# A change to a kernel

A Trainium2 kernel in raw Bass. Each change is traced through the code before it is run; then its result is given, and at the end why.

## The inputs

The reference program's inputs, by name, type and shape:

~~~text
x: float32 [32, 512, 56, 56]
L0_conv_w_lh: float32 [128, 1, 3]
L0_conv_b_lh: float32 [128]
L0_conv_w_sh: float32 [128, 1, 5]
L0_conv_b_sh: float32 [128]
L0_conv_w_mh: float32 [128, 1, 7]
L0_conv_b_mh: float32 [128]
L0_conv_w_gh: float32 [128, 1, 9]
L0_conv_b_gh: float32 [128]
L0_conv_w_lw: float32 [128, 1, 3]
L0_conv_b_lw: float32 [128]
L0_conv_w_sw: float32 [128, 1, 5]
L0_conv_b_sw: float32 [128]
L0_conv_w_mw: float32 [128, 1, 7]
L0_conv_b_mw: float32 [128]
L0_conv_w_gw: float32 [128, 1, 9]
L0_conv_b_gw: float32 [128]
L0_conv_gn_h_g: float32 [512]
L0_conv_gn_h_b: float32 [512]
L0_conv_gn_w_g: float32 [512]
L0_conv_gn_w_b: float32 [512]
L0_conv_gn_g: float32 [512]
L0_conv_gn_b: float32 [512]
L0_conv_wq: float32 [512]
L0_conv_wk: float32 [512]
L0_conv_wv: float32 [512]
L1_conv_w: float32 [16, 64, 64]
L1_conv_b: float32 [16, 64]
~~~

## The kernel

This version passes the check below. Parts that the changes do not touch are left out, as marked.

~~~python
import numpy as np
from contextlib import ExitStack
import concourse.bass as bass
from concourse import mybir
F32 = mybir.dt.float32
BF16 = mybir.dt.bfloat16
ALU = mybir.AluOpType
ACT = mybir.ActivationFunctionType
AX = mybir.AxisListType
B, C, H, W = 32, 512, 56, 56
P = 128
T = C // P
HW = H * W
KS = (3, 5, 7, 9)
NTAPS = sum(KS)
PADW = 64
PAD = 4
WIN = 7
NW = H // WIN
L = NW * NW
HEADS, HD = 16, 32
HPT = P // HD
WS, SHIFT = 8, 4
KINDS = 4
INTERIOR, SIDES, ENDS, CORNERS = range(KINDS)
COLS = 6
UNITS = COLS + 2
IN = H - 2 * SHIFT
NB3 = 3 * P
XT_SLOTS = 3
XP_BANKS = 2
Y_BANKS = 2
GROUP = 16
EPS = 1e-5
def block_positions(kind):
    out = []
    for w in range(2 if kind != CORNERS else 1):
        if kind == INTERIOR:
            out += [(w, r * WS + c) for r in range(WS) for c in range(WS)]
        elif kind == SIDES:
            out += [(2 * w + side, r * WS + SHIFT * (1 - side) + c)
                    for r in range(WS) for side in range(2) for c in range(SHIFT)]
        elif kind == ENDS:
            out += [(2 * w + end, (SHIFT * (1 - end) + r) * WS + c)
                    for end in range(2) for r in range(SHIFT) for c in range(WS)]
        else:
            out += [(2 * end + side, (SHIFT * (1 - end) + r) * WS + SHIFT * (1 - side) + c)
                    for end in range(2) for r in range(SHIFT) for side in range(2) for c in range(SHIFT)]
    return out
def build(nc, x, w_conv, b_conv, gam, wk, wv, w_win, b_win, ident_d, gmean_d, heads_d, out):
    with ExitStack() as ctx:
        def sb(name, shape, dt=F32):
            return ctx.enter_context(nc.sbuf_tensor(name, shape, dt))
        def pb(name):
            return ctx.enter_context(nc.psum_tensor(name, [P, 512], F32))
        def sem(name):
            return ctx.enter_context(nc.semaphore(name))
        ident = sb("ident", [P, P])
        gmean = sb("gmean", [P, P])
# ... lines 60 to 76 left out
        ynt = spare[0:L, 0:C]
        yj = spare[:, C:C + T * L]
        xt = sb("xt", [P, XT_SLOTS, 4 * P])
        rs = sb("rs", [P, 2, T, H])
        chs = sb("chs", [P, T])
        nm1 = sb("nm1", [P, T])
# ... lines 83 to 89 left out
        hv = sb("hv", [P, 4, 8])
        rh = sb("rh", [P, 8])
# ... lines 92 to 95 left out
        ym = sb("ym", [P, 2])
# ... lines 97 to 99 left out
        at = sb("at", [P, T, HD])
        mx = sb("mx", [P, T])
        ee = sb("ee", [P, 2, T, HD])
        ss = sb("ss", [P, 2, T])
        rd = sb("rd", [P, T])
        oo = sb("oo", [P, T])
# ... lines 106 to 109 left out
        sq2 = sb("sq2", [P, T])
        ve2 = sb("ve2", [P, T])
        r2 = sb("r2", [P, T])
        nmr2 = sb("nmr2", [P, T])
        p_xt = [pb(f"p_xt{i}") for i in range(XP_BANKS)]
        p_y = [pb(f"p_y{i}") for i in range(Y_BANKS)]
        p_col = [pb(f"p_col{i}") for i in range(2)]
        p_front, p_back = pb("p_front"), pb("p_back")
        p_ynt = p_xt[0][0:L, :]
        p_gram, p_vb = p_xt[1][:, 0:P], p_xt[1][:, P:2 * P]
        p_m1, p_v1, p_fm, p_ym = p_front[:, 0:4], p_front[:, 8:12], p_front[:, 16:32], p_front[:, 32:34]
        p_m2, p_v2 = p_back[:, 0:4], p_back[:, 8:12]
        consts_in, wwin_in, b_in = sem("consts_in"), sem("wwin_in"), sem("b_in")
        psum_clear, zeros_set, consts_set = sem("psum_clear"), sem("zeros_set"), sem("consts_set")
        split = sem("split")
        x_in = [sem(f"x_in{t}") for t in range(T)]
        out_done = [sem(f"out_done{t}") for t in range(T)]
        rowsum_done, colsum_ready, colsum_read, chsum_done = (
            sem("rowsum_done"), sem("colsum_ready"), sem("colsum_read"), sem("chsum_done"))
        m1_ready, nm1_done, sq1_done, v1_ready, ve1_done, r1_done = (
            sem("m1_ready"), sem("nm1_done"), sem("sq1_done"), sem("v1_ready"), sem("ve1_done"), sem("r1_done"))
        centred, tap_done, f_done, fstat_done = sem("centred"), sem("tap_done"), sem("f_done"), sem("fstat_done")
        fm_ready, fm_done, vh_done, rh_done, hb_done, th_done, gate_done = (
            sem("fm_ready"), sem("fm_done"), sem("vh_done"), sem("rh_done"), sem("hb_done"), sem("th_done"),
            sem("gate_done"))
        u_done, wmax_done, wgate_done, y_done, v_done = (
            sem("u_done"), sem("wmax_done"), sem("wgate_done"), sem("y_done"), sem("v_done"))
        ystat_done, ym_ready, ym_done, yvar_done, ry_done, yn_done = (
            sem("ystat_done"), sem("ym_ready"), sem("ym_done"), sem("yvar_done"), sem("ry_done"), sem("yn_done"))
        ynt_ready, ynt_done, gram_ready, att_done, exp_done, tc_done, ca_done, x1_done = (
            sem("ynt_ready"), sem("ynt_done"), sem("gram_ready"), sem("att_done"), sem("exp_done"), sem("tc_done"),
            sem("ca_done"), sem("x1_done"))
        m2_ready, nm2_done, sq2_done, v2_ready, ve2_done, r2_done, nmr2_done, xn_done = (
            sem("m2_ready"), sem("nm2_done"), sem("sq2_done"), sem("v2_ready"), sem("ve2_done"), sem("r2_done"),
            sem("nmr2_done"), sem("xn_done"))
        passed_pool, passed_pe = sem("passed_pool"), sem("passed_pe")
        gv, yq, rdone = sem("gate_var_step"), sem("pooled_norm_step"), sem("recip_done")
        xt_ready, xt_copied, mix_ready, added = sem("xt_ready"), sem("xt_copied"), sem("mix_ready"), sem("added")
        block = ctx.enter_context(nc.Block())
        TAPS2 = 2 * NTAPS
        ATT = 7
        XN = 6
        F3 = 4
        HB = 3
        BACK = UNITS * T
        def freed(n, k, places):
            return (n - 1) * BACK + (k - places + 1 if k >= places else 0)
        def wait(eng, s, value):
            if not (isinstance(value, int) and value <= 0):
                eng.wait_ge(s, value)
        def image(ap):
            return ap.rearrange("p (h w) -> p h w", w=W)
        def kind_of(j):
            return INTERIOR if j < COLS else (SIDES if j == COLS else ENDS)
# ... lines 164 to 202 left out
            def step(n, par, load):
                for t in range(T):
                    sp.wait_ge(added, (n - 1) * BACK + UNITS * (t + 1))
                    sp.dma_start(out[n - 1, t * P:(t + 1) * P, :], xs[:, 1 - par, t, :]).then_inc(out_done[t], 16)
                    if load and t > 0:
                        load_next(n, par, t - 1)
                if load:
                    load_next(n, par, T - 1)
# ... lines 211 to 220 left out
        def _(pool):
# ... lines 222 to 225 left out
            pool.memset(ones_h[:, :], 1.0 / (P * H))
            pool.memset(ones_l[:, :], 1.0).then_inc(zeros_set, 1)
            def rsqrt(dst, src, k):
                return nc.gpsimd.tensor_tensor(dst, src, mhalf[:, 0:k], ALU.pow)
            def normalise(n, par, t):
                c = slice(t, t + 1)
                pool.wait_ge(ve2_done, (n - 1) * T + t + 1)
                rsqrt(r2[:, c], ve2[:, c], 1).then_inc(r2_done, 1)
                pool.wait_ge(r2_done, (n - 1) * T + t + 1)
                nc.gpsimd.tensor_tensor(nmr2[:, c], nm2[:, c], r2[:, c], ALU.mult).then_inc(nmr2_done, 1)
                pool.wait_ge(nmr2_done, (n - 1) * T + t + 1)
                pool.sem_inc(passed_pool, 1)
                blocks = ub[:, t, :]
                forms = ([blocks[:, 0:COLS * NB3].rearrange("p (k h c) -> p k h c", k=COLS, c=WS)]
                         + sides_in(blocks[:, COLS * NB3:]) + ends_in(blocks[:, (COLS + 1) * NB3:]))
                for src, dst in zip(image_pieces(xs[:, 1 - par, t, :]), forms):
                    nc.gpsimd.tensor_scalar(dst, src, r2[:, c], nmr2[:, c], ALU.mult, ALU.add).then_inc(xn_done, 1)
            def step(n, par, front, back, ahead):
                if back:
                    for t in range(T - 1):
                        normalise(n, par, t)
                if front:
                    pool.wait_ge(ve1_done, n + 1)
                    rsqrt(r1[:, :], ve1[:, :], T).then_inc(r1_done, 1)
                if back:
                    normalise(n, par, T - 1)
                if not front:
                    return
                pool.wait_ge(vh_done, n + 1)
                rsqrt(rh[:, :], hv[:, 2, :], 8).then_inc(rh_done, 1)
                for t in range(T):
                    if t == T - 1:
                        pool.wait_ge(yvar_done, n + 1)
                        rsqrt(ry[:, :], yv[:, 1:2], 1).then_inc(ry_done, 1)
                    pool.wait_ge(wmax_done, n * T + t + 1)
                    m = image(ub[:, t, :])
                    g = th[:, 0, t, :].unsqueeze(2).broadcast_to([P, H, W])
                    nc.gpsimd.tensor_tensor(m, m, g, ALU.mult).then_inc(v_done, 1)
# ... lines 264 to 272 left out
        def _(act):
            def evac(n, *units):
                for k in units:
                    wait(act, mix_ready, freed(n, k, XT_SLOTS))
                    act.wait_ge(xt_ready, (n - 1) * BACK + k + 1)
                    w = 4 * P if k % UNITS == UNITS - 1 else NB3
                    nc.scalar.activation(xt[:, k % XT_SLOTS, 0:w], p_xt[k % XP_BANKS][:, 0:w], ACT.Copy)\
                      .then_inc(xt_copied, 1)
            def square1(n, par, t):
                act.wait_ge(x_in[t], (n + 1) * 16)
                nc.scalar.activation(junk, xs[:, par, t, :], ACT.Square, bias=nm1[:, t:t + 1],
                                     accum_out=sq1[:, t:t + 1]).then_inc(sq1_done, 1)
            def square2(n, par, t):
                act.wait_ge(m2_ready, (n - 1) * T + t + 1)
                nc.scalar.activation(nm2[:, t:t + 1], p_m2[:, t:t + 1], ACT.Copy, scale=-1.0).then_inc(nm2_done, 1)
                act.wait_ge(nm2_done, (n - 1) * T + t + 1)
                nc.scalar.activation(junk, xs[:, 1 - par, t, :], ACT.Square, bias=nm2[:, t:t + 1],
                                     accum_out=sq2[:, t:t + 1]).then_inc(sq2_done, 1)
            def var2(n, t):
                act.wait_ge(v2_ready, (n - 1) * T + t + 1)
                nc.scalar.activation(ve2[:, t:t + 1], p_v2[:, t:t + 1], ACT.Identity, bias=eps_s[:, :])\
                    .then_inc(ve2_done, 1)
            def step(n, par, front, back, ahead):
                if front:
                    act.wait_ge(m1_ready, n + 1)
                    nc.scalar.activation(nm1[:, :], p_m1, ACT.Copy, scale=-1.0).then_inc(nm1_done, 1)
                    act.wait_ge(nm1_done, n + 1)
                for order in ((1, 0), (2, 0), (2, 1), (1, 1), (2, 2), (2, 3), (1, 2), (1, 3)):
                    which, t = order
                    if which == 1 and front:
                        if t == 0 or not back:
                            wait(act, sq1_done, n * T + t)
                        else:
                            act.wait_ge(sq2_done, (n - 1) * T + (2 if t == 1 else T))
                            act.wait_ge(sq1_done, n * T + t)
                        square1(n, par, t)
                    if which == 2 and back:
                        if front:
                            act.wait_ge(sq1_done, n * T + (1 if t < 2 else 2))
                        else:
                            act.wait_ge(sq1_done, n * T)
                        wait(act, sq2_done, (n - 1) * T + t)
                        square2(n, par, t)
                    if back:
                        if order == (2, 1):
                            var2(n, 0)
                        if order == (2, 2):
                            var2(n, 1)
                            evac(n, 0)
                        if order == (2, 3):
                            var2(n, 2)
                            var2(n, 3)
                            evac(n, 1)
                        if order == (1, 2):
                            evac(n, 2, 3)
                        if order == (1, 3):
                            evac(n, 4)
                if front:
                    act.wait_ge(v1_ready, n + 1)
                    nc.scalar.activation(ve1[:, :], p_v1, ACT.Identity, bias=eps_s[:, :]).then_inc(ve1_done, 1)
                if back:
                    evac(n, 5, 6, 7)
                if front:
                    act.wait_ge(fm_ready, n + 1)
                    nc.scalar.activation(fm[:, :], p_fm, ACT.Copy).then_inc(fm_done, 1)
                if back:
                    evac(n, 8, 9)
                if front:
                    act.wait_ge(hb_done, HB * (n + 1))
                    for d in range(2):
                        for t in range(T):
                            k = d * T + t
                            nc.scalar.activation(th[:, d, t, :], ff[:, 0, d, t, :], ACT.Tanh,
                                                 scale=hv[:, 1, k:k + 1], bias=hv[:, 3, k:k + 1]).then_inc(th_done, 1)
                if back:
                    evac(n, *range(10, BACK))
                if front:
                    act.wait_ge(ym_ready, n + 1)
                    nc.scalar.activation(ym[:, :], p_ym, ACT.Copy, scale=float(P * H) / (C * L)).then_inc(ym_done, 1)
                    act.wait_ge(ynt_ready, n + 1)
                    nc.scalar.activation(ynt, p_ynt, ACT.Copy).then_inc(ynt_done, 1)
                    act.wait_ge(att_done, ATT * n + 3)
                    nc.scalar.activation(ee[:, 0, :, :], at[:, :, :], ACT.Exp).then_inc(exp_done, 1)
                    act.wait_ge(att_done, ATT * n + 7)
                    nc.scalar.activation(tc[:, :], oo[:, :], ACT.Tanh, scale=0.5).then_inc(tc_done, 1)
            act.wait_ge(zeros_set, 1)
            act.wait_ge(psum_clear, 1)
            step(0, 0, True, False, True)
            step(1, 1, True, True, True)
            with act.Fori(0, (B - 4) // 2) as it:
                step(it * 2 + 2, 0, True, True, True)
                step(it * 2 + 3, 1, True, True, True)
            step(B - 2, 0, True, True, True)
            step(B - 1, 1, True, True, False)
            step(B, 0, False, True, False)
        @block.tensor
        def _(pe):
            pe.wait_ge(psum_clear, 1)
            pe.wait_ge(zeros_set, 1)
            pe.wait_ge(consts_in, 16 * 13)
            pe.wait_ge(consts_set, 1)
            def colsum(n, par, t):
                pe.wait_ge(x_in[t], (n + 1) * 16)
                wait(pe, colsum_read, n * T + t - 1)
                v = xs[:, par, t, :].rearrange("p (g f) -> p g f", f=4 * W)
                for g in range(H // 4):
                    mm = pe.matmul(p_col[t % 2][:, 0:4 * W], ident[:, :], v[:, g, :],
                                   start=(g == 0), stop=(g == H // 4 - 1))
                mm.then_inc(colsum_ready, 1)
            def group_mean(n):
                pe.wait_ge(chsum_done, n + 1)
                pe.matmul(p_m1, gmean[:, :], chs[:, :], start=True, stop=True).then_inc(m1_ready, 1)
            def mean(n, t):
                pe.wait_ge(x1_done, (n - 1) * T + t + 1)
                wait(pe, nm2_done, (n - 1) * T + t)
                wait(pe, ve2_done, (n - 1) * T + t - 1 if t else (n - 1) * T)
                pe.matmul(p_m2[:, t:t + 1], gmean[:, :], s2[:, t:t + 1], start=True, stop=True).then_inc(m2_ready, 1)
            def var(n, t):
                pe.wait_ge(sq2_done, (n - 1) * T + t + 1)
                pe.wait_ge(nm2_done, (n - 1) * T + min(t + 2, T))
                wait(pe, ve2_done, (n - 1) * T + t)
                pe.matmul(p_v2[:, t:t + 1], gmean[:, :], sq2[:, t:t + 1], start=True, stop=True).then_inc(v2_ready, 1)
            def turn(n, k):
                t, j = divmod(k, UNITS)
                if j == 0:
                    pe.wait_ge(xn_done, (n - 1) * XN * T + XN * t + 1)
                if j >= COLS:
                    pe.wait_ge(xn_done, (n - 1) * XN * T + XN * t + (2 if j == COLS else XN))
                wait(pe, xt_copied, freed(n, k, XP_BANKS))
                if k < 2:
                    wait(pe, att_done, ATT * (n - 1) + 4)
                ps = p_xt[k % XP_BANKS]
                for b in range(3):
                    mm = pe.transpose(ps[:, b * P:(b + 1) * P], ub[:, t, j * NB3 + b * P:j * NB3 + (b + 1) * P],
                                      ident[:, :])
                if j == UNITS - 1:
                    mm = pe.transpose(ps[0:64, 3 * P:4 * P], ub[:, t, HW - 64:HW], ident[:, :])
                mm.then_inc(xt_ready, 1)
            def mix(n, k):
                t, j = divmod(k, UNITS)
                kind = kind_of(j)
                s = k % XT_SLOTS
                ps = p_y[k % Y_BANKS]
                wait(pe, added, freed(n, k, Y_BANKS))
                rhs = bpat[:, kind, :].unsqueeze(1).broadcast_to([P, 3, P])
                pe.matmul(ps[:, 0:NB3], heads[:, t, :], rhs, start=True, stop=False, skip_group_check=True)
                if j == UNITS - 1:
                    pe.matmul(ps[:, NB3:NB3 + 64], heads[:, t, :], bpat[:, CORNERS, 0:64], start=False, stop=False,
                              skip_group_check=True)
                pe.wait_ge(xt_copied, (n - 1) * BACK + k + 1)
                nb = 4 if j == UNITS - 1 else 3
                for b in range(nb):
                    for q in range(HPT):
                        rows = slice(HD * q, HD * (q + 1))
                        cols = slice(b * P + HD * q, b * P + HD * (q + 1))
                        if b == 3:
                            o, xb, wb = ps[rows, NB3:NB3 + 64], xt[0:64, s, cols], wcor[:, t * HPT + q, :]
                        else:
                            o, xb, wb = ps[rows, b * P:(b + 1) * P], xt[:, s, cols], wwin[:, kind, t * HPT + q, :]
                        mm = pe.matmul(o, xb, wb, start=False, stop=(b == nb - 1), skip_group_check=True,
                                       tile_position=(0, HD * q))
                mm.then_inc(mix_ready, 1)
            def step(n, par, front, back, ahead):
                if back:
                    mean(n, 0)
                    mean(n, 1)
                    var(n, 0)
                    mean(n, 2)
                    var(n, 1)
                    mean(n, 3)
                    turn(n, 0)
                    var(n, 2)
                    turn(n, 1)
                    var(n, 3)
                for k in range(BACK):
                    if back:
                        if 0 < k < BACK - 1:
                            turn(n, k + 1)
                        mix(n, k)
                    if front and k == 3:
                        pe.wait_ge(sq1_done, (n + 1) * T)
                        pe.matmul(p_v1, gmean[:, :], sq1[:, :], start=True, stop=True).then_inc(v1_ready, 1)
                    if front and k == 6:
                        pe.wait_ge(fstat_done, n + 1)
                        pe.matmul(p_fm, ones_h[:, :], fs[:, :], start=True, stop=True).then_inc(fm_ready, 1)
                if not front:
                    return
                if ahead:
                    colsum(n + 1, 1 - par, 0)
                    colsum(n + 1, 1 - par, 1)
                pe.wait_ge(ystat_done, n + 1)
                pe.matmul(p_ym, ones_h[:, :], ys[:, :], start=True, stop=True).then_inc(ym_ready, 1)
                if ahead:
                    colsum(n + 1, 1 - par, 2)
                wait(pe, xt_copied, n * BACK)
                pe.wait_ge(yn_done, T * (n + 1))
                pe.sem_inc(passed_pe, 1)
                for t in range(T):
                    mm = pe.transpose(p_ynt[:, t * P:(t + 1) * P], y[:, t, :], ident[:, :])
                mm.then_inc(ynt_ready, 1)
                pe.wait_ge(ynt_done, n + 1)
                pe.sem_inc(passed_pe, 1)
                for t in range(T):
                    for q in range(HPT):
                        rows = slice(HD * q, HD * (q + 1))
                        cols = slice(t * P + HD * q, t * P + HD * (q + 1))
                        pe.matmul(p_gram[rows, HD * t:HD * (t + 1)], ynt[:, cols], ynt[:, cols],
                                  start=True, stop=True, tile_position=(0, HD * q))
                for q in range(HPT):
                    rows = slice(HD * q, HD * (q + 1))
                    v = ynt.rearrange("p (t q c) -> p t q c", t=T, q=HPT)[:, :, q, :]
                    mm = pe.matmul(p_vb[rows, :], ones_l[:, :], v, start=True, stop=True, tile_position=(0, HD * q))
                mm.then_inc(gram_ready, 1)
                if ahead:
                    colsum(n + 1, 1 - par, 3)
                    group_mean(n + 1)
            for t in range(T):
                colsum(0, 0, t)
            group_mean(0)
            step(0, 0, True, False, True)
            pe.wait_ge(wwin_in, 32)
            step(1, 1, True, True, True)
            with pe.Fori(0, (B - 4) // 2) as it:
                step(it * 2 + 2, 0, True, True, True)
                step(it * 2 + 3, 1, True, True, True)
            step(B - 2, 0, True, True, True)
            step(B - 1, 1, True, True, False)
            step(B, 0, False, True, False)
        @block.vector
        def _(dve):
            v = nc.vector
            for ps in p_xt + p_y + p_col + [p_front, p_back]:
                last = v.memset(ps[:, :], 0.0)
            last.then_inc(psum_clear, 1)
            dve.wait_ge(zeros_set, 1)
            dve.wait_ge(b_in, 16 * 4)
            v.memset(bpat[:, :, :], 0.0).then_inc(split, 1)
            v.tensor_copy(heads[:, :, :].rearrange("p t c -> p (t c)"), ub[:, 1, 0:T * P])
# ... lines 511 to 529 left out
            def bcast(ap, w):
                return ap.unsqueeze(2).broadcast_to([P, ap.shape[1], w])
            def add_units(n, par, *units):
                for k in units:
                    t, j = divmod(k, UNITS)
                    ps = p_y[k % Y_BANKS]
                    dve.wait_ge(mix_ready, (n - 1) * BACK + k + 1)
                    if j < COLS:
                        m = image(xs[:, 1 - par, t, :])[:, SHIFT:SHIFT + IN, SHIFT + WS * j:SHIFT + WS * (j + 1)]
                        pairs = [(m, ps[:, 0:NB3].rearrange("p (h c) -> p h c", c=WS))]
                    else:
                        im = image_pieces(xs[:, 1 - par, t, :])
                        pairs = zip(im[1:2], sides_in(ps)) if j == COLS else zip(im[2:], ends_in(ps))
                    for m, product in pairs:
                        ins = v.tensor_tensor(m, product, m, ALU.add)
                    ins.then_inc(added, 1)
            def rowsum(n, par, t):
                dve.wait_ge(x_in[t], (n + 1) * 16)
                v.tensor_reduce(rs[:, 0, t, :], image(xs[:, par, t, :]), AX.X, ALU.add).then_inc(rowsum_done, 1)
            def colsum_read_out(n, t):
                dve.wait_ge(colsum_ready, n * T + t + 1)
                v.tensor_reduce(rs[:, 1, t, :], p_col[t % 2][:, 0:4 * W].rearrange("p (f w) -> p w f", w=W),
                                AX.X, ALU.add).then_inc(colsum_read, 1)
            def channel_sums(n):
                dve.wait_ge(rowsum_done, (n + 1) * T)
                v.tensor_reduce(chs[:, :], rs[:, 0, :, :], AX.X, ALU.add).then_inc(chsum_done, 1)
            def convs(n, par, back):
                dve.wait_ge(nm1_done, n + 1)
                dve.wait_ge(colsum_read, (n + 1) * T)
                for d in range(2):
                    v.scalar_tensor_tensor(xp[:, d, :, PAD:PAD + H], bcast(nm1[:, :], H), float(H), rs[:, d, :, :],
                                           ALU.mult, ALU.add).then_inc(centred, 1)
                dve.wait_ge(centred, 2 * (n + 1))
                count, last = 0, {}
                for tap in range(max(KS)):
                    for d in range(2):
                        for t in range(T):
                            if tap >= KS[t]:
                                continue
                            src = xp[:, d, t, PAD + tap - KS[t] // 2:PAD + tap - KS[t] // 2 + H]
                            wi = sum(KS[:t]) + tap
                            dst = ff[:, 0, d, t, :]
                            if tap == 0:
                                ins = v.tensor_scalar(dst, src, wc[:, d, wi:wi + 1], None, ALU.mult)
                            else:
                                dve.wait_ge(tap_done, TAPS2 * n + last[d, t])
                                ins = v.scalar_tensor_tensor(dst, src, wc[:, d, wi:wi + 1], dst, ALU.mult, ALU.add)
                            ins.then_inc(tap_done, 1)
                            count += 1
                            last[d, t] = count
                    if back and tap in (2, 4, 6):
                        add_units(n, par, tap // 2 - 1)
                assert count == TAPS2
            def conv_stats(n):
                dve.wait_ge(r1_done, n + 1)
                dve.wait_ge(tap_done, TAPS2 * (n + 1))
                for d in range(2):
                    v.scalar_tensor_tensor(ff[:, 0, d, :, :], ff[:, 0, d, :, :], 1.0 / H, bcast(r1[:, :], H),
                                           ALU.mult, ALU.mult).then_inc(f_done, 1)
                dve.wait_ge(f_done, F3 * n + 2)
                f = ff[:, 0, :, :, :].rearrange("p d t h -> p (d t) h")
                v.tensor_tensor(f, f, bcast(bc[:, :, :].rearrange("p d t -> p (d t)"), H), ALU.add).then_inc(f_done, 1)
                dve.wait_ge(f_done, F3 * n + 3)
                v.tensor_tensor(ff[:, 1, :, :, :], ff[:, 0, :, :, :], ff[:, 0, :, :, :], ALU.mult).then_inc(f_done, 1)
                dve.wait_ge(f_done, F3 * (n + 1))
                v.tensor_reduce(fs[:, :], ff[:, :, :, :, :].rearrange("p a d t h -> p (a d t) h"), AX.X, ALU.add)\
                 .then_inc(fstat_done, 1)
            def gate_var(n):
                dve.wait_ge(fm_done, n + 1)
                v.tensor_tensor(hv[:, 0, :], fm[:, 0:8], fm[:, 0:8], ALU.mult).then_inc(gv, 1)
                dve.wait_ge(gv, 2 * n + 1)
                v.tensor_tensor(hv[:, 0, :], fm[:, 8:16], hv[:, 0, :], ALU.subtract).then_inc(gv, 1)
                dve.wait_ge(gv, 2 * n + 2)
                v.tensor_scalar(hv[:, 2, :], hv[:, 0, :], 0.0, EPS, ALU.max, ALU.add).then_inc(vh_done, 1)
            def gate_affine(n):
                dve.wait_ge(rh_done, n + 1)
                v.tensor_tensor(hv[:, 1, :], rh[:, :], gmb[:, 0:2, :].rearrange("p a t -> p (a t)"), ALU.mult)\
                 .then_inc(hb_done, 1)
                dve.wait_ge(hb_done, HB * n + 1)
                v.tensor_tensor(hv[:, 3, :], fm[:, 0:8], hv[:, 1, :], ALU.mult).then_inc(hb_done, 1)
                dve.wait_ge(hb_done, HB * n + 2)
                v.tensor_tensor(hv[:, 3, :], gmb[:, 2:4, :].rearrange("p a t -> p (a t)"), hv[:, 3, :],
                                ALU.subtract).then_inc(hb_done, 1)
            def gates(n):
                dve.wait_ge(th_done, 2 * T * (n + 1))
                v.scalar_tensor_tensor(th[:, 0, :, :], th[:, 0, :, :], 1.0, bcast(r1[:, :], H), ALU.add, ALU.mult)\
                 .then_inc(gate_done, 1)
                v.tensor_scalar(th[:, 1, :, :], th[:, 1, :, :], 0.25, 0.25, ALU.mult, ALU.add).then_inc(gate_done, 1)
            def gate_columns(n, par, t, between, after):
                if t == 0:
                    dve.wait_ge(gate_done, 2 * (n + 1))
                if not (isinstance(n, int) and n == 0):
                    dve.wait_ge(xt_ready, (n - 1) * BACK + UNITS * (t + 1))
                m = image(ub[:, t, :])
                g = th[:, 1, t, :].unsqueeze(1).broadcast_to([P, H, W])
                v.scalar_tensor_tensor(m, image(xs[:, par, t, :]), nm1[:, t:t + 1], g, ALU.add, ALU.mult)\
                 .then_inc(u_done, 1)
                add_units(n, par, *between)
                dve.wait_ge(u_done, n * T + t + 1)
                q = pm[:, :]
                wait(dve, y_done, n * T + t)
                v.tensor_reduce(q, ub[:, t, :].rearrange("p (k w) -> p k w", w=WIN), AX.X, ALU.max)\
                 .then_inc(wmax_done, 1)
                add_units(n, par, *after)
                dve.wait_ge(wmax_done, n * T + t + 1)
                q3 = q.rearrange("p (h k) -> p h k", k=NW)
                v.tensor_tensor(q3, q3, bcast(th[:, 0, t, :], NW), ALU.mult).then_inc(wgate_done, 1)
                dve.wait_ge(wgate_done, n * T + t + 1)
                v.tensor_reduce(y[:, t, :], q.rearrange("p (a r k) -> p a k r", r=WIN, k=NW), AX.X, ALU.max)\
                 .then_inc(y_done, 1)
            def pooled_sums(n):
                dve.wait_ge(y_done, T * (n + 1))
                yf = y[:, :, :].rearrange("p t l -> p (t l)")
                v.tensor_reduce(ys[:, 0:1], yf, AX.X, ALU.add)
                v.scalar_tensor_tensor(yj, yf, 1.0, yf, ALU.mult, ALU.mult, accum_out=ys[:, 1:2])\
                 .then_inc(ystat_done, 1)
            def pooled_var(n):
                dve.wait_ge(ym_done, n + 1)
                v.tensor_tensor(yv[:, 0:1], ym[:, 0:1], ym[:, 0:1], ALU.mult).then_inc(yq, 1)
                dve.wait_ge(yq, 5 * n + 1)
                v.tensor_tensor(yv[:, 0:1], ym[:, 1:2], yv[:, 0:1], ALU.subtract).then_inc(yq, 1)
                dve.wait_ge(yq, 5 * n + 2)
                v.tensor_scalar(yv[:, 1:2], yv[:, 0:1], 0.0, EPS, ALU.max, ALU.add).then_inc(yvar_done, 1)
            def pooled_norm(n):
                dve.wait_ge(ry_done, n + 1)
                v.tensor_scalar(ab[:, 0, :], gmb[:, 4, :], ry[:, 0:1], None, ALU.mult).then_inc(yq, 1)
                dve.wait_ge(yq, 5 * n + 3)
                v.tensor_scalar(ab[:, 1, :], ab[:, 0, :], ym[:, 0:1], None, ALU.mult).then_inc(yq, 1)
                dve.wait_ge(yq, 5 * n + 4)
                v.tensor_tensor(ab[:, 2, :], gmb[:, 5, :], ab[:, 1, :], ALU.subtract).then_inc(yq, 1)
                dve.wait_ge(yq, 5 * n + 5)
                for t in range(T):
                    v.tensor_scalar(y[:, t, :], y[:, t, :], ab[:, 0, t:t + 1], ab[:, 2, t:t + 1],
                                    ALU.mult, ALU.add).then_inc(yn_done, 1)
            def logits(n):
                g = p_gram.rearrange("p (t c) -> p t c", t=T)
                vb = p_vb.rearrange("p (t c) -> p t c", t=T)
                dve.wait_ge(gram_ready, n + 1)
                v.tensor_tensor(at[:, :, :], g, wqk_s[:, :, :], ALU.mult).then_inc(att_done, 1)
                dve.wait_ge(att_done, ATT * n + 1)
                v.tensor_reduce(mx[:, :], at[:, :, :], AX.X, ALU.max).then_inc(att_done, 1)
                dve.wait_ge(att_done, ATT * n + 2)
                v.tensor_tensor(at[:, :, :], at[:, :, :], bcast(mx[:, :], HD), ALU.subtract).then_inc(att_done, 1)
                v.tensor_tensor(ee[:, 1, :, :], vb, wv_s[:, :, :], ALU.mult).then_inc(att_done, 1)
            def attend(n):
                dve.wait_ge(exp_done, n + 1)
                dve.wait_ge(att_done, ATT * n + 4)
                v.tensor_tensor(ee[:, 1, :, :], ee[:, 0, :, :], ee[:, 1, :, :], ALU.mult).then_inc(att_done, 1)
                dve.wait_ge(att_done, ATT * n + 5)
                v.tensor_reduce(ss[:, :, :].rearrange("p a t -> p (a t)"),
                                ee[:, :, :, :].rearrange("p a t c -> p (a t) c"), AX.X, ALU.add).then_inc(att_done, 1)
                dve.wait_ge(att_done, ATT * n + 6)
                v.reciprocal(rd[:, :], ss[:, 0, :]).then_inc(rdone, 1)
                dve.wait_ge(rdone, n + 1)
                v.tensor_tensor(oo[:, :], ss[:, 1, :], rd[:, :], ALU.mult).then_inc(att_done, 1)
            def channel_gate(n):
                dve.wait_ge(tc_done, n + 1)
                v.tensor_scalar(ca[:, :], tc[:, :], 0.5, 0.5, ALU.mult, ALU.add).then_inc(ca_done, 1)
                dve.wait_ge(ca_done, n + 1)
            def first_out(n, par, t):
                dve.wait_ge(v_done, n * T + t + 1)
                v.scalar_tensor_tensor(xs[:, par, t, :], ub[:, t, :], ca[:, t:t + 1], xs[:, par, t, :],
                                       ALU.mult, ALU.add, accum_out=s2[:, t:t + 1]).then_inc(x1_done, 1)
            def step(n, par, front, back, ahead):
                def units(*ks):
                    if back:
                        add_units(n, par, *ks)
                if not front:
                    units(*range(BACK))
                    return
                convs(n, par, back)
                units(3, 4)
                conv_stats(n)
                units(5, 6)
                gate_var(n)
                units(7, 8)
                gate_affine(n)
                units(9, 10)
                gates(n)
                for t, (between, after) in enumerate((((11, 12), (13, 14, 15)), ((16, 17, 18), (19, 20, 21)),
                                                      ((22, 23, 24), (25, 26, 27)), ((28, 29), (30, 31)))):
                    gate_columns(n, par, t, between if back else (), after if back else ())
                m, mpar = n + 1, 1 - par
                pooled_sums(n)
                if ahead:
                    rowsum(m, mpar, 0)
                    colsum_read_out(m, 0)
                pooled_var(n)
                if ahead:
                    rowsum(m, mpar, 1)
                    colsum_read_out(m, 1)
                pooled_norm(n)
                if ahead:
                    rowsum(m, mpar, 2)
                    colsum_read_out(m, 2)
                logits(n)
                if ahead:
                    rowsum(m, mpar, 3)
                    channel_sums(m)
                attend(n)
                channel_gate(n)
                first_out(n, par, 0)
                if ahead:
                    colsum_read_out(m, 3)
                for t in range(1, T):
                    first_out(n, par, t)
            for t in range(T):
                rowsum(0, 0, t)
                colsum_read_out(0, t)
            channel_sums(0)
            step(0, 0, True, False, True)
            step(1, 1, True, True, True)
            with dve.Fori(0, (B - 4) // 2) as it:
                step(it * 2 + 2, 0, True, True, True)
                step(it * 2 + 3, 1, True, True, True)
            step(B - 2, 0, True, True, True)
# ... lines 746 to 764 left out
    ident = np.eye(P, dtype=np.float32)
    gmean = np.kron(np.eye(P // GROUP), np.full((GROUP, GROUP), 1.0 / (GROUP * HW))).astype(np.float32)
# ... lines 767 to 772 left out
def kernel(**inputs):
# ... lines 774 to 777 left out
    def per_tile(names):
        return np.concatenate([g[k].reshape(P, -1) for k in names], axis=1)
    hs, ws = ("lh", "sh", "mh", "gh"), ("lw", "sw", "mw", "gw")
    ident, gmean, heads = shape_constants()
# ... lines 782 to 796 left out
    args = [nc.dram_tensor(k + "_in", v.shape, mybir.dt.from_np(v.dtype), kind="ExternalInput").ap() for k, v in arrays.items()]
    out = nc.dram_tensor("out", (B, C, HW), F32, kind="ExternalOutput").ap()
# ... lines 799 to 802 left out
~~~

## The check

Each version is built for the chip and then run in the instruction-level simulator with its race detector on. The run must end, and the outputs must be finite and agree with the reference within bounds. A version can fail by a data race, a semaphore race, a deadlock, NaN or inf, wrong values, a read of memory that it has not written, or a refusal by the build. The simulator fills memory that was never written with NaN and refuses most reads of bytes that still belong to an earlier tile.

## Change 1, to the kernel above

~~~diff
--- before.py
+++ after.py
@@ -29,7 +29,7 @@
 NB3 = 3 * P
 XT_SLOTS = 3
 XP_BANKS = 2
-Y_BANKS = 2
+Y_BANKS = 4
 GROUP = 16
 EPS = 1e-5
 def block_positions(kind):
@@ -113,11 +113,11 @@
         nmr2 = sb("nmr2", [P, T])
         p_xt = [pb(f"p_xt{i}") for i in range(XP_BANKS)]
         p_y = [pb(f"p_y{i}") for i in range(Y_BANKS)]
-        p_col = [pb(f"p_col{i}") for i in range(2)]
+        p_col = p_y
         p_front, p_back = pb("p_front"), pb("p_back")
         p_ynt = p_xt[0][0:L, :]
         p_gram, p_vb = p_xt[1][:, 0:P], p_xt[1][:, P:2 * P]
-        p_m1, p_v1, p_fm, p_ym = p_front[:, 0:4], p_front[:, 8:12], p_front[:, 16:32], p_front[:, 32:34]
+        p_m1, p_v1, p_fm, p_ym = p_front[:, 0:T], p_front[:, 8:12], p_front[:, 16:32], p_front[:, 32:34]
         p_m2, p_v2 = p_back[:, 0:4], p_back[:, 8:12]
         consts_in, wwin_in, b_in = sem("consts_in"), sem("wwin_in"), sem("b_in")
         psum_clear, zeros_set, consts_set = sem("psum_clear"), sem("zeros_set"), sem("consts_set")
@@ -242,17 +242,20 @@
                     nc.gpsimd.tensor_scalar(dst, src, r2[:, c], nmr2[:, c], ALU.mult, ALU.add).then_inc(xn_done, 1)
             def step(n, par, front, back, ahead):
                 if back:
-                    for t in range(T - 1):
-                        normalise(n, par, t)
+                    normalise(n, par, 0)
+                    normalise(n, par, 1)
                 if front:
                     pool.wait_ge(ve1_done, n + 1)
                     rsqrt(r1[:, :], ve1[:, :], T).then_inc(r1_done, 1)
                 if back:
-                    normalise(n, par, T - 1)
+                    normalise(n, par, 2)
+                if front:
+                    pool.wait_ge(vh_done, n + 1)
+                    rsqrt(rh[:, :], hv[:, 2, :], 8).then_inc(rh_done, 1)
+                if back:
+                    normalise(n, par, 3)
                 if not front:
                     return
-                pool.wait_ge(vh_done, n + 1)
-                rsqrt(rh[:, :], hv[:, 2, :], 8).then_inc(rh_done, 1)
                 for t in range(T):
                     if t == T - 1:
                         pool.wait_ge(yvar_done, n + 1)
@@ -278,8 +281,12 @@
                     w = 4 * P if k % UNITS == UNITS - 1 else NB3
                     nc.scalar.activation(xt[:, k % XT_SLOTS, 0:w], p_xt[k % XP_BANKS][:, 0:w], ACT.Copy)\
                       .then_inc(xt_copied, 1)
+            def group_mean(n, t):
+                act.wait_ge(m1_ready, n * T + t + 1)
+                nc.scalar.activation(nm1[:, t:t + 1], p_m1[:, t:t + 1], ACT.Copy, scale=-1.0).then_inc(nm1_done, 1)
             def square1(n, par, t):
                 act.wait_ge(x_in[t], (n + 1) * 16)
+                act.wait_ge(nm1_done, n * T + t + 1)
                 nc.scalar.activation(junk, xs[:, par, t, :], ACT.Square, bias=nm1[:, t:t + 1],
                                      accum_out=sq1[:, t:t + 1]).then_inc(sq1_done, 1)
             def square2(n, par, t):
@@ -293,40 +300,27 @@
                 nc.scalar.activation(ve2[:, t:t + 1], p_v2[:, t:t + 1], ACT.Identity, bias=eps_s[:, :])\
                     .then_inc(ve2_done, 1)
             def step(n, par, front, back, ahead):
-                if front:
-                    act.wait_ge(m1_ready, n + 1)
-                    nc.scalar.activation(nm1[:, :], p_m1, ACT.Copy, scale=-1.0).then_inc(nm1_done, 1)
-                    act.wait_ge(nm1_done, n + 1)
-                for order in ((1, 0), (2, 0), (2, 1), (1, 1), (2, 2), (2, 3), (1, 2), (1, 3)):
-                    which, t = order
-                    if which == 1 and front:
-                        if t == 0 or not back:
-                            wait(act, sq1_done, n * T + t)
-                        else:
-                            act.wait_ge(sq2_done, (n - 1) * T + (2 if t == 1 else T))
-                            act.wait_ge(sq1_done, n * T + t)
-                        square1(n, par, t)
-                    if which == 2 and back:
-                        if front:
-                            act.wait_ge(sq1_done, n * T + (1 if t < 2 else 2))
-                        else:
-                            act.wait_ge(sq1_done, n * T)
+                if back:
+                    for t in range(T):
+                        act.wait_ge(sq1_done, n * T + T - 1 if front else n * T)
                         wait(act, sq2_done, (n - 1) * T + t)
                         square2(n, par, t)
-                    if back:
-                        if order == (2, 1):
+                        if t == 1:
                             var2(n, 0)
-                        if order == (2, 2):
+                        if t == 2:
                             var2(n, 1)
                             evac(n, 0)
-                        if order == (2, 3):
+                        if t == 3:
                             var2(n, 2)
                             var2(n, 3)
                             evac(n, 1)
-                        if order == (1, 2):
-                            evac(n, 2, 3)
-                        if order == (1, 3):
-                            evac(n, 4)
+                if front:
+                    act.wait_ge(sq1_done, n * T + T - 1)
+                    if back:
+                        act.wait_ge(sq2_done, n * T)
+                    square1(n, par, T - 1)
+                if back:
+                    evac(n, 2, 3, 4)
                 if front:
                     act.wait_ge(v1_ready, n + 1)
                     nc.scalar.activation(ve1[:, :], p_v1, ACT.Identity, bias=eps_s[:, :]).then_inc(ve1_done, 1)
@@ -346,17 +340,42 @@
                                                  scale=hv[:, 1, k:k + 1], bias=hv[:, 3, k:k + 1]).then_inc(th_done, 1)
                 if back:
                     evac(n, *range(10, BACK))
-                if front:
-                    act.wait_ge(ym_ready, n + 1)
-                    nc.scalar.activation(ym[:, :], p_ym, ACT.Copy, scale=float(P * H) / (C * L)).then_inc(ym_done, 1)
-                    act.wait_ge(ynt_ready, n + 1)
-                    nc.scalar.activation(ynt, p_ynt, ACT.Copy).then_inc(ynt_done, 1)
-                    act.wait_ge(att_done, ATT * n + 3)
-                    nc.scalar.activation(ee[:, 0, :, :], at[:, :, :], ACT.Exp).then_inc(exp_done, 1)
-                    act.wait_ge(att_done, ATT * n + 7)
-                    nc.scalar.activation(tc[:, :], oo[:, :], ACT.Tanh, scale=0.5).then_inc(tc_done, 1)
+                if not front:
+                    return
+                m, mpar = n + 1, 1 - par
+                act.wait_ge(ym_ready, n + 1)
+                nc.scalar.activation(ym[:, :], p_ym, ACT.Copy, scale=float(P * H) / (C * L)).then_inc(ym_done, 1)
+                if ahead:
+                    group_mean(m, 0)
+                    act.wait_ge(sq1_done, m * T)
+                    square1(m, mpar, 0)
+                    group_mean(m, 1)
+                act.wait_ge(ynt_ready, n + 1)
+                if ahead:
+                    act.wait_ge(sq1_done, m * T + 1)
+                else:
+                    act.wait_ge(sq1_done, m * T)
+                nc.scalar.activation(ynt, p_ynt, ACT.Copy).then_inc(ynt_done, 1)
+                if ahead:
+                    group_mean(m, 2)
+                act.wait_ge(att_done, ATT * n + 3)
+                nc.scalar.activation(ee[:, 0, :, :], at[:, :, :], ACT.Exp).then_inc(exp_done, 1)
+                if ahead:
+                    act.wait_ge(gram_ready, n + 1)
+                    square1(m, mpar, 1)
+                    group_mean(m, 3)
+                act.wait_ge(att_done, ATT * n + 7)
+                nc.scalar.activation(tc[:, :], oo[:, :], ACT.Tanh, scale=0.5).then_inc(tc_done, 1)
+                if ahead:
+                    act.wait_ge(sq1_done, m * T + 2)
+                    square1(m, mpar, 2)
             act.wait_ge(zeros_set, 1)
             act.wait_ge(psum_clear, 1)
+            for t in range(T):
+                group_mean(0, t)
+                if t < T - 1:
+                    wait(act, sq1_done, t)
+                    square1(0, 0, t)
             step(0, 0, True, False, True)
             step(1, 1, True, True, True)
             with act.Fori(0, (B - 4) // 2) as it:
@@ -373,15 +392,17 @@
             pe.wait_ge(consts_set, 1)
             def colsum(n, par, t):
                 pe.wait_ge(x_in[t], (n + 1) * 16)
-                wait(pe, colsum_read, n * T + t - 1)
+                wait(pe, added, (n - 2) * BACK + BACK - T + t + 1)
                 v = xs[:, par, t, :].rearrange("p (g f) -> p g f", f=4 * W)
                 for g in range(H // 4):
-                    mm = pe.matmul(p_col[t % 2][:, 0:4 * W], ident[:, :], v[:, g, :],
+                    mm = pe.matmul(p_col[t][:, 0:4 * W], ident[:, :], v[:, g, :],
                                    start=(g == 0), stop=(g == H // 4 - 1))
                 mm.then_inc(colsum_ready, 1)
-            def group_mean(n):
-                pe.wait_ge(chsum_done, n + 1)
-                pe.matmul(p_m1, gmean[:, :], chs[:, :], start=True, stop=True).then_inc(m1_ready, 1)
+            def group_mean(n, t):
+                pe.wait_ge(chsum_done, n * T + t + 1)
+                wait(pe, nm1_done, n * T + t)
+                wait(pe, ym_done, n)
+                pe.matmul(p_m1[:, t:t + 1], gmean[:, :], chs[:, t:t + 1], start=True, stop=True).then_inc(m1_ready, 1)
             def mean(n, t):
                 pe.wait_ge(x1_done, (n - 1) * T + t + 1)
                 wait(pe, nm2_done, (n - 1) * T + t)
@@ -408,12 +429,14 @@
                 if j == UNITS - 1:
                     mm = pe.transpose(ps[0:64, 3 * P:4 * P], ub[:, t, HW - 64:HW], ident[:, :])
                 mm.then_inc(xt_ready, 1)
-            def mix(n, k):
+            def mix(n, k, front):
                 t, j = divmod(k, UNITS)
                 kind = kind_of(j)
                 s = k % XT_SLOTS
                 ps = p_y[k % Y_BANKS]
                 wait(pe, added, freed(n, k, Y_BANKS))
+                if front and k < T:
+                    pe.wait_ge(colsum_read, n * T + k + 1)
                 rhs = bpat[:, kind, :].unsqueeze(1).broadcast_to([P, 3, P])
                 pe.matmul(ps[:, 0:NB3], heads[:, t, :], rhs, start=True, stop=False, skip_group_check=True)
                 if j == UNITS - 1:
@@ -443,13 +466,14 @@
                     turn(n, 0)
                     var(n, 2)
                     turn(n, 1)
+                    mix(n, 0, front)
                     var(n, 3)
-                for k in range(BACK):
+                for k in range(1, BACK):
                     if back:
-                        if 0 < k < BACK - 1:
+                        if k < BACK - 1:
                             turn(n, k + 1)
-                        mix(n, k)
-                    if front and k == 3:
+                        mix(n, k, front)
+                    if front and k == 2:
                         pe.wait_ge(sq1_done, (n + 1) * T)
                         pe.matmul(p_v1, gmean[:, :], sq1[:, :], start=True, stop=True).then_inc(v1_ready, 1)
                     if front and k == 6:
@@ -458,12 +482,13 @@
                 if not front:
                     return
                 if ahead:
-                    colsum(n + 1, 1 - par, 0)
-                    colsum(n + 1, 1 - par, 1)
+                    for t in range(T):
+                        colsum(n + 1, 1 - par, t)
                 pe.wait_ge(ystat_done, n + 1)
                 pe.matmul(p_ym, ones_h[:, :], ys[:, :], start=True, stop=True).then_inc(ym_ready, 1)
                 if ahead:
-                    colsum(n + 1, 1 - par, 2)
+                    group_mean(n + 1, 0)
+                    group_mean(n + 1, 1)
                 wait(pe, xt_copied, n * BACK)
                 pe.wait_ge(yn_done, T * (n + 1))
                 pe.sem_inc(passed_pe, 1)
@@ -484,11 +509,12 @@
                     mm = pe.matmul(p_vb[rows, :], ones_l[:, :], v, start=True, stop=True, tile_position=(0, HD * q))
                 mm.then_inc(gram_ready, 1)
                 if ahead:
-                    colsum(n + 1, 1 - par, 3)
-                    group_mean(n + 1)
+                    group_mean(n + 1, 2)
+                    group_mean(n + 1, 3)
             for t in range(T):
                 colsum(0, 0, t)
-            group_mean(0)
+            for t in range(T):
+                group_mean(0, t)
             step(0, 0, True, False, True)
             pe.wait_ge(wwin_in, 32)
             step(1, 1, True, True, True)
@@ -501,7 +527,7 @@
         @block.vector
         def _(dve):
             v = nc.vector
-            for ps in p_xt + p_y + p_col + [p_front, p_back]:
+            for ps in p_xt + p_y + [p_front, p_back]:
                 last = v.memset(ps[:, :], 0.0)
             last.then_inc(psum_clear, 1)
             dve.wait_ge(zeros_set, 1)
@@ -548,13 +574,13 @@
                 v.tensor_reduce(rs[:, 0, t, :], image(xs[:, par, t, :]), AX.X, ALU.add).then_inc(rowsum_done, 1)
             def colsum_read_out(n, t):
                 dve.wait_ge(colsum_ready, n * T + t + 1)
-                v.tensor_reduce(rs[:, 1, t, :], p_col[t % 2][:, 0:4 * W].rearrange("p (f w) -> p w f", w=W),
+                v.tensor_reduce(rs[:, 1, t, :], p_col[t][:, 0:4 * W].rearrange("p (f w) -> p w f", w=W),
                                 AX.X, ALU.add).then_inc(colsum_read, 1)
-            def channel_sums(n):
-                dve.wait_ge(rowsum_done, (n + 1) * T)
-                v.tensor_reduce(chs[:, :], rs[:, 0, :, :], AX.X, ALU.add).then_inc(chsum_done, 1)
+            def channel_sum(n, t):
+                dve.wait_ge(rowsum_done, n * T + t + 1)
+                v.tensor_reduce(chs[:, t:t + 1], rs[:, 0, t, :], AX.X, ALU.add).then_inc(chsum_done, 1)
             def convs(n, par, back):
-                dve.wait_ge(nm1_done, n + 1)
+                dve.wait_ge(nm1_done, (n + 1) * T)
                 dve.wait_ge(colsum_read, (n + 1) * T)
                 for d in range(2):
                     v.scalar_tensor_tensor(xp[:, d, :, PAD:PAD + H], bcast(nm1[:, :], H), float(H), rs[:, d, :, :],
@@ -577,8 +603,8 @@
                             ins.then_inc(tap_done, 1)
                             count += 1
                             last[d, t] = count
-                    if back and tap in (2, 4, 6):
-                        add_units(n, par, tap // 2 - 1)
+                    if back and tap == 4:
+                        add_units(n, par, 0)
                 assert count == TAPS2
             def conv_stats(n):
                 dve.wait_ge(r1_done, n + 1)
@@ -698,45 +724,39 @@
                     units(*range(BACK))
                     return
                 convs(n, par, back)
+                units(1, 2)
+                conv_stats(n)
                 units(3, 4)
-                conv_stats(n)
+                gate_var(n)
                 units(5, 6)
-                gate_var(n)
-                units(7, 8)
                 gate_affine(n)
-                units(9, 10)
+                units(7, 8, 9)
                 gates(n)
-                for t, (between, after) in enumerate((((11, 12), (13, 14, 15)), ((16, 17, 18), (19, 20, 21)),
-                                                      ((22, 23, 24), (25, 26, 27)), ((28, 29), (30, 31)))):
+                for t, (between, after) in enumerate((((10, 11, 12), (13, 14, 15, 16)), ((17, 18, 19), (20, 21, 22)),
+                                                      ((23, 24, 25), (26, 27, 28)), ((29, 30, 31), ()))):
                     gate_columns(n, par, t, between if back else (), after if back else ())
                 m, mpar = n + 1, 1 - par
+                def sums(t):
+                    if ahead:
+                        rowsum(m, mpar, t)
+                        colsum_read_out(m, t)
+                        channel_sum(m, t)
                 pooled_sums(n)
-                if ahead:
-                    rowsum(m, mpar, 0)
-                    colsum_read_out(m, 0)
+                sums(0)
                 pooled_var(n)
-                if ahead:
-                    rowsum(m, mpar, 1)
-                    colsum_read_out(m, 1)
+                sums(1)
                 pooled_norm(n)
-                if ahead:
-                    rowsum(m, mpar, 2)
-                    colsum_read_out(m, 2)
+                sums(2)
                 logits(n)
-                if ahead:
-                    rowsum(m, mpar, 3)
-                    channel_sums(m)
+                sums(3)
                 attend(n)
                 channel_gate(n)
-                first_out(n, par, 0)
-                if ahead:
-                    colsum_read_out(m, 3)
-                for t in range(1, T):
+                for t in range(T):
                     first_out(n, par, t)
             for t in range(T):
                 rowsum(0, 0, t)
                 colsum_read_out(0, t)
-            channel_sums(0)
+                channel_sum(0, t)
             step(0, 0, True, False, True)
             step(1, 1, True, True, True)
             with dve.Fori(0, (B - 4) // 2) as it:
~~~

### Trace

1. The hunks, in order.
   - `Y_BANKS` goes from 2 to 4, `p_col = p_y`, and `p_m1` is spelled with `T`.
   - Pool: `r1` now comes after normalise 1, and `rh` before normalise 3.
   - ACT: new per-tile `group_mean`. `square1` waits on `nm1_done`; tiles 0..2 of image n+1 are squared in step n, tile 3 in step n+1. `junk`, `sq1`, `nm1` and `ynt` are touched.
   - PE: `colsum` loses its `colsum_read` wait and gains one on `added`. `group_mean(n, t)` is per tile, and `mix` waits on `colsum_read` for k < T. `mix(n, 0)` moves before `var(n, 3)`, and the `p_v1` matmul moves to k == 2.
   - DVE: `p_col` leaves the memset list, `channel_sum` is per tile, `convs` waits for `nm1_done` at (n+1)*T, units are redistributed, and `sums(t)` is added.

2. PSUM space: 2 `p_xt` + 4 `p_y` + `p_front` + `p_back` = 8 banks, as before (2+2+2+2). The memset list still covers all eight.

3. Can `colsum(m, t)`, with m = n+1, overwrite a product that DVE has not added? It writes `p_y[t]`. The last users of banks 0..3 in step n are units 28..31. The wait is `(m - 2) * BACK + BACK - T + t + 1` = (n-1)*32 + 29 + t, which is exactly unit 28+t added. For m = 1 the values are -3..0, so the wait is skipped, and no mix has run by then.

4. Without the old `colsum_read` wait, can `colsum(1, t)` overwrite `colsum(0, t)` before it is read? In step 0 PE first waits `fstat_done` ≥ 1. DVE reaches that increment only after `convs` waited `colsum_read` ≥ 4. In later steps the mixes with k = 0..3 wait `colsum_read` at n*T+k+1 before reusing banks 0..3, and step 3's `added` waits follow. The hazard closes. Step B has no front, and step B-1 issued no colsum, so the skipped wait there is harmless.

5. Accumulation bits in the shared bank: colsum starts with `start=(g == 0)` and each mix with `start=True`. The Trainium skill's PSUM page states that such a first matmul clears the whole 2 KiB bank's bits on the quadrants written. Both cover 128 partitions, so the 224 colsum columns do not leak into the 384 or 448 mix columns.

6. Mix with four banks: for k = 4, `freed` gives (n-1)*32+1; for k = 31, (n-1)*32+28. Unit k-4 is the bank's previous user, so the counts match.

7. Start of a back step: does early `mix(n, 0)` block? It needs `xt_copied` 1, that is `evac(n, 0)`, which ACT issues after `square2` 2 and `var2` 1. Those need `mean(n, 2)` and `var(n, 1)`, both issued earlier on PE; `turn(n, 0)` is earlier too. `var(n, 2)` needs `nm2_done` 4, from `square2` 3 after `evac(0)`. `var(n, 3)` follows with `sq2_done` 4. No circle forms.

8. `p_v1` at k == 2: PE waits `sq1_done` (n+1)*T after `mix(n, 2)`, which needs evac 2. ACT issues `square1(n, 3)` before `evac(n, 2, 3, 4)`. Evac 4 needs turn 4, at k = 3; turn 4 needs `xt_copied` 3. ACT then waits `v1_ready`, already issued.

9. Middle of the step:
   - Unit 0 is added at tap 4 and units 1, 2 before `conv_stats`, so `mix(6)` (added 3) proceeds and `p_fm` waits `fstat_done`.
   - `conv_stats` needs `r1_done`; Pool needs only normalise 0, 1 and `ve1_done` first.
   - ACT evac 7 needs turn 7 (k = 6, before `p_fm`) and `mix_ready` 5.
   - `vh_done` needs units 3, 4; `rh` then needs normalise 2, whose `var2` is already done.
   - Units 7..9 need `mix(9)`: added 6 (units up to 5, present) and evac 9, which ACT does before waiting `hb_done`.

10. Last trips: `gate_columns` 3 waits `xt_ready` 32. Turn 31 follows `mix(29)`, which needs added 26, and DVE has added 29 units (0..28). Then 29, 30, 31 follow; `mix(31)` needs added 28. The distribution 10–12, 13–16, 17–19, 20–22, 23–25, 26–28, 29–31 covers every unit once. Turn 24 needs normalise 3, which Pool does after `rh` and before its gate loop.

11. Tail order, looking for a deadlock:
    - PE issues four colsums (needing DMA and `added` only), then `p_ym`, then `group_mean(m, 0)` and `(m, 1)`.
    - DVE: `sums(0)`, `pooled_var` (needs `ym_done`), `sums(1)`, `pooled_norm`, `sums(2)`, `logits`, `sums(3)`.
    - ACT: `ym`, mean 0, `square1` 0, mean 1, `ynt`, mean 2, exp, `square1` 1, mean 3, tc, `square1` 2.
    - PE's mean 2 needs `chsum_done` m*T+3, before `logits`. Mean 3 needs the sum after `logits`, which needs only `gram_ready`. `attend` needs exp, before ACT's mean 3. This is acyclic.
    - `load_next` is left out in its details; the SP block is unchanged.

12. `p_front` as one bank: `group_mean(m, t)` waits `nm1_done` m*T+t and `ym_done` m, so ACT's reads have ended. `p_v1` comes after `sq1_done` (n+1)*T, which follows `nm1_done` 4(n+1). `p_fm` follows `fstat_done`, hence `r1_done` and `ve1_done`; `p_ym` follows DVE's `fm_done` wait through `ystat_done`. No collision.

13. Is `nm1` overwritten too early? Its readers in image n are `convs` (`centred` waited) and `gate_columns` (`u_done` waited by DVE for each t). DVE's `chsum_done` for m comes after those waits and gates `m1_ready`. `chs[:, t]` is rewritten only after `convs` waited `nm1_done` (n+1)*T. `sq1` is rewritten only after ACT waited `v1_ready`.

14. `junk` is declared in left-out lines; if it lies in `spare`, does it meet `yj` and `ynt`? `square1(m, 0)` follows `ym_ready`, hence `ystat_done` and the end of `yj`. `ynt` waits `sq1_done` m*T+1. `square1(m, 1)` waits `gram_ready`, and the Trainium skill's TensorE page says matmuls complete in program order, so every `ynt` read is over. The next `yj` write follows `r1_done`, hence all four squares, and tile 3 waited `sq2_done` n*T. Each `junk` write waits for the one before it.

15. Ends: the ACT prologue squares tiles 0..2 of image 0 and step 0 squares tile 3. In step B-1 the `else` waits `sq1_done` B*T, already reached; step B's `square2` waits the same value. Each counter has one incrementing engine, and its increments on compute instructions are ordered.

16. Weighing: the riskiest new access is `colsum` writing into mix banks. It is closed by `wait(pe, added, (n - 2) * BACK + BACK - T + t + 1)` on one side and `pe.wait_ge(colsum_read, n * T + k + 1)` on the other. No fault was found, and the forecast is a pass, with the residual risk in left-out aliases.

Verdict before the run: it passes the check (chance of passing: 87 in 100).

### Result

The version passed the check.

## Why change 1 passed

A near version deadlocked:

~~~text
DeadlockException: Deadlock detected!
simulate(): machine quiescent with 57 timeline(s) still parked — deadlock:
  core 0 I-1867: parked on SemWait { wait: SyncWait { sync_type: semaphore, id: 158, ant_name: Some("v2_ready"), wait_mode: sem_ge_imm, wait_value: Some(128), wait_reg: None }, receive_overhead_ns: 8 }
  core 0 I-262: parked on SemWait { wait: SyncWait { sync_type: semaphore, id: 171, ant_name: Some("added"), wait_mode: sem_ge_imm, wait_value: Some(1000), wait_reg: None }, receive_overhead_ns: 0 }
[cut]
~~~

From that version to this one:

~~~diff
--- before.py
+++ after.py
@@ -430,5 +430,5 @@
                     mm = pe.transpose(ps[0:64, 3 * P:4 * P], ub[:, t, HW - 64:HW], ident[:, :])
                 mm.then_inc(xt_ready, 1)
-            def mix(n, k):
+            def mix(n, k, front):
                 t, j = divmod(k, UNITS)
                 kind = kind_of(j)
@@ -436,5 +436,5 @@
                 ps = p_y[k % Y_BANKS]
                 wait(pe, added, freed(n, k, Y_BANKS))
-                if k < T:
+                if front and k < T:
                     pe.wait_ge(colsum_read, n * T + k + 1)
                 rhs = bpat[:, kind, :].unsqueeze(1).broadcast_to([P, 3, P])
@@ -467,5 +467,5 @@
                     var(n, 2)
                     turn(n, 1)
-                    mix(n, 0)
+                    mix(n, 0, front)
                     var(n, 3)
                 for k in range(1, BACK):
@@ -473,5 +473,5 @@
                         if k < BACK - 1:
                             turn(n, k + 1)
-                        mix(n, k)
+                        mix(n, k, front)
                     if front and k == 2:
                         pe.wait_ge(sq1_done, (n + 1) * T)
~~~

The riskiest move shares PSUM banks: `p_col = p_y` lets column sums for the next image land in the banks of units 28 to 31. One side is closed by `wait(pe, added, (n - 2) * BACK + BACK - T + t + 1)`, which for image n+1 is (n-1)*32 + 29 + t, meaning unit 28+t has been added. The other side is closed in `mix` by `pe.wait_ge(colsum_read, n * T + k + 1)`, which must apply only where column sums exist.

The near version had `if k < T:`. In `step(B, 0, False, True, False)` no column sums exist for image 32, since step B-1 has `ahead` False. `colsum_read` ends at 32*4 = 128, but `mix(32, 0)` waits for 129. The tensor engine stops before `var(n, 3)`, so `v2_ready` stays at 127. The message shows a wait for 128, which is `var2(32, 3)`, and a wait for `added` at 1000 = 31*32 + 8, likely the first output store of the last step. The message names neither engine; the code identifies both waits, and the tensor engine's own park falls in the cut part.

`if front and k < T:` skips that unreachable wait. The deciding rule comes from the code: a wait must not exceed the increments ever issued.

On a chip. No chip run of this version is shown, and a pass in the simulator leaves that open.

The trace in hindsight. Step 4 decided it, with step 3: both sides of the bank sharing are closed, and step 4 notes that step B has no front and that step B-1 issued no column sums. It calls the skipped wait "harmless"; the near run shows that keeping it would deadlock.

Step 13 has one false phrase: "Its readers in image n are `convs`" and `gate_columns`. `square1` also reads `bias=nm1[:, t:t + 1]`. That read is closed because the tensor engine waits `sq1_done` at (n+1)*T before `p_v1`, ahead of the next `group_mean`.

Step 11 notes `load_next` as left out, and step 14 guesses where `junk` lies. The pass settles both doubts for the simulator only.

To carry over. When PSUM banks are given to a second use and a cross-use wait is added, check in the last step, which produces no next image, that the wait's target is among the increments actually issued.
